# A change to a kernel

A Trainium2 kernel in raw Bass. Each change is traced through the code before it is run; then its result is given, and at the end why.

## The inputs

From the reference program:

~~~python
kernel_name = 'mk_flamingo_gated_d1_seqx_r8_277a4f'
~~~

The reference program's inputs, by name, type and shape:

~~~text
x: float32 [8, 256, 256]
ctx_2048: float32 [8, 64, 256]
g_xattn: float32 [1]
g_ffn: float32 [1]
L0_xattn_ln_w: float32 [256]
L0_xattn_ln_b: float32 [256]
L0_xattn_wq: float32 [2048, 256]
L0_xattn_wq_scale: float32 []
L0_xattn_q_in_scale: float32 [256]
L0_xattn_wqx: float32 [2048, 256]
L0_xattn_wqx_scale: float32 []
L0_xattn_qx_in_scale: float32 [256]
L0_xattn_wk: float32 [1024, 256]
L0_xattn_wk_scale: float32 []
L0_xattn_k_in_scale: float32 [256]
L0_xattn_wv: float32 [1024, 256]
L0_xattn_wv_scale: float32 []
L0_xattn_v_in_scale: float32 [256]
L0_xattn_w_kv_x: float32 [2048, 256]
L0_xattn_qln_w: float32 [128]
L0_xattn_qln_b: float32 [128]
L0_xattn_kln_w: float32 [128]
L0_xattn_kln_b: float32 [128]
L0_xattn_qxln_w: float32 [128]
L0_xattn_qxln_b: float32 [128]
L0_xattn_kxln_w: float32 [128]
L0_xattn_kxln_b: float32 [128]
L0_xattn_wproj: float32 [256, 4096]
L0_xattn_proj_w_scale: float32 []
L0_xattn_proj_in_scale: float32 []
L0_xattn_proj_smooth: float32 [4096]
L0_ffn_gate_w: float32 [8, 256]
L0_ffn_w1: float32 [8, 256, 176]
L0_ffn_w3: float32 [8, 256, 176]
L0_ffn_w2: float32 [8, 176, 256]
L0_ffn_sw1: float32 [256, 352]
L0_ffn_sw3: float32 [256, 352]
L0_ffn_sw2: float32 [352, 256]
~~~

## The kernel

This version passes the check below. Parts that the changes do not touch are left out, as marked.

~~~python
import math
from contextlib import ExitStack
import concourse.bass as bass
from concourse import mybir
F32 = mybir.dt.float32
F16 = mybir.dt.float16
BF16 = mybir.dt.bfloat16
U16 = mybir.dt.uint16
ALU = mybir.AluOpType
ACT = mybir.ActivationFunctionType
AX = mybir.AxisListType
P = 128
B, S, SC, H = 8, 256, 64, 256
G, HPG, D = 8, 2, 128
NH = G * HPG
HC = H // P
ST = S // P
E, I, SHARED = 8, 176, 352
# ... lines 19 to 23 left out
CU = 2
UNITS = FC // CU
STEPS = B * G
# ... lines 27 to 30 left out
NT = B * ST
# ... lines 32 to 35 left out
WSCALE = 256.0
Q8 = 1.0 / 256.0
FP8MAX = 448.0 * Q8
PSCALE, VSCALE = 1024.0, 64.0
RNE7 = 1.5 * 2.0 ** 30
HOLDS = 3
FRONT_G = 2
TAIL_G = 6
WQ, WQX, WK, WKX, WVX, WV, WB = 0, 256, 512, 640, 768, 896, 1024
# ... lines 45 to 50 stand in the diff
def build(nc, x, wallT, wpT, w1T, w3T, w2s, gateT, ctxT, vecs, scal, ident, expert_rows, out):
    ctx = ExitStack()
    with ctx:
        def sb(name, shape, dt):
# ... lines 55 to 62 stand in the diff
        stage = sb("stage", [P, 2, HC, WB], F32)
        vec = sb("vec", [P, NVEC], F32)
        scl = sb("scl", [P, 8], F32)
        idt = sb("idt", [P, P], F32)
        qmap = sb("qmap", [P, 4], F32)
# ... lines 68 to 96 left out
        zf = sb("zf", [P, ST, H], F32)
        lnT = z
# ... lines 99 to 101 left out
        raw = sb("raw", [P, 2, NU, D], F32)
        sq = sb("sq", [P, 2, NU, D], F32)
        ss = sb("ss", [P, 2, NU], F32)
        var = sb("var", [P, 2, NU], F32)
# ... lines 106 to 124 stand in the diff
        assert 3 * WF + EC * P <= HC * G * WB
# ... lines 126 to 131 left out
        UW = CU * P
        UN = HC * UW + HC * UW + CU * H
        fstage = [sq_flat[:, 0:UN], raw_flat[:, 0:UN]]
        q_flat = qT[:, :, :, :, :].rearrange("p a k h s -> p a (k h s)")
# ... lines 136 to 143 stand in the diff
        small = sq_flat[:, UN:UN + 8 * te]
# ... lines 145 to 150 left out
        ld_w = [sem("ld_w0"), sem("ld_w1")]
        ld_ffn = [sem("ld_ffn0"), sem("ld_ffn1")]
        exps_set, tanh_done, consts = sem("exps_set"), sem("tanh_done"), sem("consts")
        w_summed, w_scaled, w_centred, w_hi_done, w_lo_done = (sem("w_" + n) for n in (
            "summed", "scaled", "centred", "hi_done", "lo_done"))
        ctx_hi_done = sem("ctx_hi_done")
# ... lines 157 to 170 stand in the diff
        f_stored = [sem("f_stored0"), sem("f_stored1")]
        def done(eng, s, step):
            if isinstance(step, int) and step < 0:
                return
            eng.wait_ge(s, step + 1)
        def live(step, steps=STEPS):
            return not isinstance(step, int) or 0 <= step < steps
        def tile(buf, i):
# ... lines 179 to 184 stand in the diff
        def unit_parts(u, w1, w3, w2):
# ... lines 186 to 190 left out
            s0, d0 = 2 * HC * UW, u * CU * H
# ... lines 192 to 197 left out
        def _(sp):
            xt = x.rearrange("(t p) h -> p t h", p=P)
            sp.dma_start(xs[:, 0:ST, :], xt[:, 0:ST, :]).then_inc(ld_x0, 16)
# ... lines 201 to 215 stand in the diff
                    dst = fstage[u % 2][:, k * HC * UW:(k + 1) * HC * UW].rearrange("p (c n) -> p c n", c=HC)[:, :, 0:n]
                    sp.dma_start(dst, srcw[:, u * UW:u * UW + n].rearrange("(c p) n -> p c n", p=P)).then_inc(ld_ffn[u % 2], 16)
            def load_down(u):
                for j in range(u * CU, u * CU + CU):
                    rows = min(P, IT - j * P)
# ... lines 221 to 236 stand in the diff
                load_down(u)
# ... lines 238 to 246 left out
        def _(pe):
            def split3(o, lh, ll, rh, rl_, start=True, stop=True):
                nc.tensor.matmul(o, lh, rh, start=start, stop=False)
                nc.tensor.matmul(o, lh, rl_, start=False, stop=False)
                return nc.tensor.matmul(o, ll, rh, start=False, stop=stop)
            def proj(o, kind, rows, col, n):
                for c in range(HC):
                    l = xq[:, kind, c, rows]
# ... lines 255 to 261 stand in the diff
                                                   idt[:, :])
                last.then_inc(s, 1)
            def tick(b, g):
                n0 = b * G + g
                wcol = g * WB
                def par(lag):
                    return (g - lag) % 2
# ... lines 269 to 288 left out
                def project_q(n, t):
                    o, s = (A0, mm_q0) if t == 0 else (A1, mm_q1)
                    if t == 0:
                        done(pe, fr_xq, b)
                        if isinstance(b, int):
                            pe.wait_ge(w_lo_done, g + 1)
# ... lines 295 to 304 stand in the diff
                    last.then_inc(s, 1)
# ... lines 306 to 312 left out
                def project_x(n):
                    done(pe, fr_cx, b)
                    done(pe, a_q1, n)
                    for c in range(HC):
                        wh, wl = (w[:, c, wcol + WKX:wcol + WV] for w in (w_hi, w_lo))
                        ch, cl = (x_[:, c, :, :].rearrange("p a n -> p (a n)") for x_ in (cx_hi, cx_lo))
# ... lines 319 to 379 stand in the diff
                        done(pe, d_x1, b - 2 if g < LAGS else b - 1)
                    for j in range(2 * HPG):
                        for t in range(ST):
                            row = (j // HPG) * NH + og * HPG + j % HPG
                            last = nc.tensor.matmul(JB[:, t * H:(t + 1) * H], cq[:, p, j, t * P:(t + 1) * P], wp[:, row, :],
                                                    start=(og == 0 and j == 0 and t == 0),
                                                    stop=(og == G - 1 and j == 2 * HPG - 1), skip_group_check=True)
# ... lines 387 to 450 stand in the diff
            for g in range(G):
                tick(0, g)
# ... lines 453 to 455 left out
            def logits(t0, t1, bank):
                for t in range(t0, t1):
                    r = slice(t * P, (t + 1) * P)
                    for c in range(HC):
                        last = split3(bank[:, t * E:(t + 1) * E], zT_hi[:, c, r], zT_lo[:, c, r], gate_hi[:, c, :],
                                      gate_lo[:, c, :], start=(c == 0), stop=(c == HC - 1))
                return last
# ... lines 463 to 466 left out
            def ffn_up(blk, j, weights_next=False):
# ... lines 468 to 488 left out
                up((A0, A1)[j % 2], w1_hi, w1_lo).then_inc(f_h, 1)
                done(pe, f_a, m - 2)
                up(A1 if first and j == 0 else (S0, S1)[j % 2], w3_hi, w3_lo, weights_next).then_inc(f_g, 1)
            def ffn_down(m, j, blk=0):
                n = P if j < FC - 1 else FLAST
# ... lines 494 to 504 stand in the diff
                    begin, end = j == 0 and t % 2 == 0, j == FC - 1
# ... lines 506 to 556 left out
        def _(act):
# ... lines 558 to 567 stand in the diff
            def scale(k):
                act.wait_ge(ld_w[k % 2], 16 * (k // 2 + 1))
# ... lines 570 to 582 left out
            def tick(b, g):
                n0 = b * G + g
                def par(lag):
                    return (g - lag) % 2
# ... lines 587 to 603 left out
                def read_x(n, p):
# ... lines 605 to 608 left out
                    nc.scalar.activation(vx_hi[:, g, :], A1[:, D:2 * D], ACT.Copy, scale=VSCALE / WSCALE).then_inc(a_x, 1)
                def key_maps(n, p):
# ... lines 611 to 635 stand in the diff
                    for j in range(HPG * ST):
                        last = nc.scalar.activation(probx[:, p, j, :], S0[:, j * SC:(j + 1) * SC], ACT.Exp,
# ... lines 638 to 677 stand in the diff
                        ffn_tick(0, 3)
# ... lines 679 to 702 stand in the diff
# ... lines 703 to 753 left out
        def _(dve):
# ... lines 755 to 799 left out
            def tail1(tb):
# ... lines 801 to 807 stand in the diff
            def sum_heads(k):
                dve.wait_ge(ld_w[k % 2], 16 * (k // 2 + 1))
# ... lines 810 to 816 left out
            def centre(k, c):
                dve.wait_ge(w_summed, 2 * k + 2)
                for q, (w, m0, n) in enumerate(((WQ, 0, HPG), (WQX, HPG, HPG), (WK, 2 * HPG, 1), (WKX, 2 * HPG + 1, 1))):
                    hd = stage[:, k % 2, c, w:w + n * D].rearrange("p (h d) -> p h d", d=D)
                    mean = msum[:, c, m0:m0 + n].rearrange("p (h o) -> p h o", o=1).to_broadcast([P, n, D])
                    scale = WSCALE if w == WKX else vec[:, C_INS + 2 * q + c:C_INS + 2 * q + c + 1]
# ... lines 823 to 840 left out
            def tick(b, g):
                n0 = b * G + g
                def par(lag):
                    return (g - lag) % 2
                def maxima(n, p, k):
# ... lines 846 to 848 left out
                    if k == 0:
# ... lines 850 to 861 stand in the diff
                    nc.vector.scalar_tensor_tensor(v_lo[:, g, :, :], ov[:, :, 1, :], vscale[:, 0:1], v_hi[:, g, :, :], ALU.mult,
                                                   ALU.subtract).then_inc(d_v, 1)
                def low_vx(n):
                    done(dve, a_x, n)
# ... lines 866 to 875 stand in the diff
                    done(dve, g_u, n - 2)
                    nc.vector.tensor_reduce(ss[:, p, 0:UK], sq[:, p, 0:UK, :], AX.X, ALU.add).then_inc(d_ssq, 1)
# ... lines 878 to 881 left out
                def variances(n, p):
                    done(dve, a_x, n)
                    nc.vector.tensor_reduce(ss[:, p, UK:NU], sq[:, p, UK:NU, :], AX.X, ALU.add).then_inc(d_ss, 1)
                    done(dve, d_ss, n)
                    nc.vector.scalar_tensor_tensor(var[:, p, UK:NU], ss[:, p, UK:NU], 1.0 / D, epsw[:, UK:NU], ALU.mult, ALU.add
                                                   ).then_inc(d_var, 1)
# ... lines 888 to 893 stand in the diff
                    nc.vector.tensor_scalar(cq[:, p, :, :], yb[:, p, :, :], FP8MAX, -FP8MAX, ALU.min, ALU.max).then_inc(d_clip, 1)
                    done(dve, d_clip, n)
                    bits = cq[:, p, :, :].bitcast(U16)
                    nc.vector.tensor_scalar(bits, bits, RNE7, RNE7, ALU.add, ALU.subtract).then_inc(d_rnd, 1)
# ... lines 898 to 900 left out
                tail = live(n0) and live(b - 1, B)
                preps = prep_at.get(g, ()) if isinstance(b, int) and b == 0 else ()
                if isinstance(n0, int) and n0 >= STEPS:
                    if g == 0:
                        for k in range(2): read_q(n0 - 1, par(1), k)
# ... lines 906 to 917 stand in the diff
                        maxima(n0 - 1, par(1), 2)
                        round_out(n0 - 4, par(4))
# ... lines 920 to 932 stand in the diff
# ... lines 933 to 937 left out
                if tail and g == LAGS: residual(b - 1)
# ... lines 939 to 948 stand in the diff
# ... lines 949 to 952 left out
# ... lines 953 to 961 stand in the diff
# ... lines 962 to 968 left out
                    if g == G - 1:
                        done(dve, mm_x, n0)
# ... lines 971 to 977 stand in the diff
            front1(0)
            nc.vector.memset(raw[:, :, UKX, :], 0.0)
# ... lines 980 to 1042 left out
            def best(k_, t0, t1, k):
# ... lines 1044 to 1049 left out
                src = lg[:, r, :] if k == 0 else rest
# ... lines 1051 to 1059 left out
            def weights(k_, t0, t1):
# ... lines 1061 to 1072 left out
                nc.vector.tensor_tensor(cw2[:, r, E:2 * E], w, cwh[:, r, :], ALU.subtract).then_inc(f_cw, 1)
            def ffn_tick(blk, j):
                m = blk * FC + j
                n = P if j < FC - 1 else FLAST
# ... lines 1077 to 1083 stand in the diff
                            last.then_inc(f_out, 1)
# ... lines 1085 to 1131 left out
        def _(pool):
# ... lines 1133 to 1147 left out
            def tail(tb):
# ... lines 1149 to 1151 left out
            def prepare(k):
                pool.wait_ge(w_hi_done, k + 1)
                w = slice(k * WB, (k + 1) * WB)
                nc.gpsimd.tensor_tensor(w_lo[:, :, w], stage[:, k % 2, :, :], w_hi[:, :, w], ALU.subtract).then_inc(w_lo_done, 1)
            def tick(b, g):
                n0 = b * G + g
                def par(lag):
# ... lines 1159 to 1169 stand in the diff
                    done(pool, s_var, n)
                    rsqrt(rstd[:, p, u], var[:, p, u], w).then_inc(s_rstd, 1)
                    done(pool, s_rstd, n)
                    nc.gpsimd.tensor_tensor(raw[:, p, u, :], raw[:, p, u, :],
                                            rstd[:, p, u].rearrange("p (u o) -> p u o", o=1).to_broadcast([P, w, D]),
                                            ALU.mult).then_inc(s_done, 1)
# ... lines 1176 to 1181 stand in the diff
                if g == 1 and live(n0): front(b + 1, 1)
                for k in preps[-1:]:
                    prepare(k)
                if live(n0):
                    if g == 0: front(b + 1, 0)
                    if g == LAGS and live(b - 1, B): tail(b - 1)
# ... lines 1188 to 1200 left out
            def ffn_tick(blk, j):
                m = blk * FC + j
                n = P if j < FC - 1 else FLAST
# ... lines 1204 to 1211 stand in the diff
                ffn_tick(0, j)
# ... lines 1213 to 1219 left out
def kernel(**inputs):
# ... lines 1221 to 1242 left out
    arrays = {
# ... lines 1244 to 1246 left out
        "w2s": np.concatenate([ffn("sw2")[:C0 * P], ffn("w2").reshape(E * I, H), ffn("sw2")[C0 * P:]], axis=0),
        "gateT": ffn("gate_w").T, "ctxT": a["ctx_2048"].reshape(B * SC, H).T, "vecs": vecs, "scal": scal,
# ... lines 1249 to 1255 stand in the diff
    r = run_bass_kernel_spmd(nc, [arrays], core_ids=[0])
    return r.results[0]["out"].reshape(B, S, H)
~~~

## The check

Each version is built for the chip and then run in the instruction-level simulator with its race detector on. The run must end, and the outputs must be finite and agree with the reference within bounds. A version can fail by a data race, a semaphore race, a deadlock, NaN or inf, wrong values, a read of memory that it has not written, or a refusal by the build. The simulator fills memory that was never written with NaN and refuses most reads of bytes that still belong to an earlier tile.

## Change 1, to the kernel above

~~~diff
--- before.py
+++ after.py
@@ -45,6 +45,10 @@
 NORM = 6
 UQ, UK, UKX, NU = 0, ST * 2 * HPG, ST * 2 * HPG + ST, ST * 2 * HPG + ST + 1
 KT = S + SC
+PJ = HPG * ST
+PSELF = ST * PJ * P
+PCOLS = 2 * PSELF + 2 * PJ * SC
+PX0 = 2 * PSELF // P
 C_LNW, C_LNB, C_INS, C_QW, C_KW, C_QXW, C_KXW, C_SM = 0, 2, 4, 12, 14, 16, 18, 20
 NVEC = C_SM + 2 * NH
 S_WQ, S_WQX, S_WK, S_WV, S_PIN, S_PW, S_GX, S_GF = range(8)
@@ -55,8 +59,8 @@
             return ctx.enter_context(nc.sbuf_tensor(name, shape, dt))
         def sem(name):
             return ctx.enter_context(nc.semaphore(name))
-        A0, A1, T0, T1, S0, S1, VB, JB = (ctx.enter_context(nc.psum_tensor(n, [P, 512], F32))
-                                          for n in ("A0", "A1", "T0", "T1", "S0", "S1", "VB", "JB"))
+        A0, A1, T0, XB, S0, S1, VB, JB = (ctx.enter_context(nc.psum_tensor(n, [P, 512], F32))
+                                          for n in ("A0", "A1", "T0", "XB", "S0", "S1", "VB", "JB"))
         w_hi = sb("w_hi", [P, HC, G * WB], F16)
         w_lo = sb("w_lo", [P, HC, G * WB], F16)
         wp = sb("wp", [P, 2 * NH, H], F16)
@@ -106,19 +110,20 @@
         rstd = sb("rstd", [P, 2, NU], F32)
         qT = sb("qT", [P, 2, 2, HPG, S], F32)
         kT = sb("kT", [P, 2, KT], F32)
-        prob = sb("prob", [P, 2, HPG * ST, S], F32)
+        prob = sb("prob", [P, 2, ST, HPG * ST, P], F32)
         probx = sb("probx", [P, 2, HPG * ST, SC], F32)
         nmx = sb("nmx", [P, 2, 8], F32)
         lsum = sb("lsum", [P, 2, 8], F32)
         rl = sb("rl", [P, 2, 8], F32)
-        pT = sb("pT", [P, 2, 5, HPG * S], F16)
+        psrc = sb("psrc", [P, 2, PCOLS], F16)
+        pT = sb("pT", [P, 2, PCOLS // P, P], F16)
         v_hi = sb("v_hi", [P, G, ST, D], F16)
         v_lo = sb("v_lo", [P, G, ST, D], F16)
         vx_hi = sb("vx_hi", [P, G, D], F16)
         vx_lo = sb("vx_lo", [P, G, D], F16)
         yb = sb("yb", [P, 2, 2 * HPG, S], BF16)
         cq = yb[:, :, :, :].bitcast(F16)
-        ctx_f = prob[:, 0, :, :].rearrange("p a s -> p (a s)").rearrange("p (c n) -> p c n", c=HC)
+        ctx_f = prob[:, 0, :, :, :].rearrange("p k j s -> p (k j s)").rearrange("p (c n) -> p c n", c=HC)
         zT_hi, zT_lo = (stage[:, k, :, :].rearrange("p c n -> p (c n)").bitcast(F16).rearrange("p (c n) -> p c n", c=HC)
                         for k in range(2))
         WF = HC * FC * P
@@ -136,8 +141,7 @@
         act_s = q_flat[:, 0, :].rearrange("p (k n) -> p k n", k=2)
         act_a = q_flat[:, 1, :].rearrange("p (k n) -> p k n", k=2)
         act_b = zq[:, :, :, :].rearrange("p k c s -> p (k c s)").bitcast(F32).rearrange("p (k n) -> p k n", k=2)
-        a_hi = pT[:, 0, 0:3, :]
-        a_lo = pT[:, 1, 0:3, :]
+        a_hi, a_lo = (pT[:, k, 0:12, :].rearrange("p (k a) s -> p k (a s)", k=3) for k in range(2))
         yout = v_lo[:, :, :, :].rearrange("p g t d -> p (g t d)").bitcast(F32)[:, 0:BT * H].rearrange("p (t h) -> p t h", h=H)
         cwT = v_hi[:, :, :, :].rearrange("p g t d -> p (g t d)")[0:2 * E, 0:NT * P]
         te = NT * E
@@ -157,14 +161,15 @@
         fr_st, fr_var, fr_rs, fr_sub, fr_z1, fr_z2, fr_T, fr_ln, fr_y, fr_q, fr_xq, fr_cx = (sem("fr_" + n) for n in (
             "st", "var", "rs", "sub", "z1", "z2", "T", "ln", "y", "q", "xq", "cx"))
         ta_st, ta_var, ta_rs, ta_sub, ta_z, ta_T, ta_hi, ta_lo = (sem("ta_" + n) for n in ("st", "var", "rs", "sub", "z", "T", "hi", "lo"))
-        mm_q0, mm_q1, mm_kv, mm_x, mm_qT, mm_qxT, mm_kT, mm_s0, mm_s1, mm_sx, mm_p0, mm_p1, mm_px, mm_core, mm_xo_half, \
-            mm_xo, mm_out = (sem("mm_" + n) for n in "q0 q1 kv x qT qxT kT s0 s1 sx p0 p1 px core xo_half xo out".split())
-        a_q0, a_q1, a_kv, a_x, a_kT, a_e0, a_e1, a_ex, a_p0, a_p1, a_px, a_core, a_xo = (
-            sem("a_" + n) for n in "q0 q1 kv x kT e0 e1 ex p0 p1 px core xo".split())
-        d_v, d_vx, d_ss, d_var, d_qT, d_qxT, d_m0, d_m1, d_mx, d_rl, d_p0, d_p1, d_px, d_clip, d_rnd, d_cq, d_x1 = (
-            sem("d_" + n) for n in "v vx ss var qT qxT m0 m1 mx rl p0 p1 px clip rnd cq x1".split())
-        d_ssq, d_varq = sem("d_ssq"), sem("d_varq")
-        g_rstdq, g_uq, g_rstd, g_u, g_norm = (sem("g_" + n) for n in "rstdq uq rstd u norm".split())
+        mm_q0, mm_q1, mm_kv, mm_x, mm_qT, mm_qxT, mm_kT, mm_s0, mm_s1, mm_sx, mm_core, mm_xo, mm_out = (
+            sem("mm_" + n) for n in "q0 q1 kv x qT qxT kT s0 s1 sx core xo out".split())
+        ld_pT = sem("ld_pT")
+        a_q0, a_q1, a_kv, a_x, a_kT, a_e0, a_e1, a_ex, a_ph, a_core, a_xo = (
+            sem("a_" + n) for n in "q0 q1 kv x kT e0 e1 ex ph core xo".split())
+        d_v, d_vx, d_ss, d_var, d_qT, d_qxT, d_m0, d_m1, d_mx, d_rl, d_clip, d_rnd, d_cq, d_x1 = (
+            sem("d_" + n) for n in "v vx ss var qT qxT m0 m1 mx rl clip rnd cq x1".split())
+        d_ssq, d_varq, d_ls = sem("d_ssq"), sem("d_varq"), sem("d_ls")
+        g_rstdq, g_uq, g_rstd, g_u, g_norm, g_pl = (sem("g_" + n) for n in "rstdq uq rstd u norm pl".split())
         f_whi, f_wlo, f_lgm, f_lgr, f_lg, f_rt, f_ex, f_cwm, f_cw, f_cwT, f_cwTs, f_h, f_g, f_bc, f_silu, f_a, f_b, f_ahi, \
             f_alo, f_y, f_out = (sem("f_" + n) for n in (
                 "whi wlo lgm lgr lg rt ex cwm cw cwT cwTs h g bc silu a b ahi alo y out").split())
@@ -179,6 +184,8 @@
             return buf[:, i, :] if isinstance(i, int) else buf[:, bass.ds(i, 1), :].rearrange("p a h -> p (a h)")
         def cols(buf, start, n):
             return buf[:, :, start:start + n] if isinstance(start, int) else buf[:, :, bass.ds(start, n)]
+        def pair(p):
+            return psrc[:, p, 2 * PSELF:].rearrange("p (j k c) -> p j k c", k=2, c=SC)
         prep_at = {0: (1, 2)} | {g: (g + 2,) for g in range(1, G - 2)}
         def routed(j):
             return C0 <= j < C0 + EC
@@ -201,15 +208,29 @@
             sp.dma_start(vec[:, :], vecs).then_inc(ld_vec, 16)
             sp.dma_start(scl[:, :], scal.to_broadcast([P, 8])).then_inc(ld_vec, 16)
             sp.dma_start(idt[:, :], ident).then_inc(ld_vec, 16)
-            for k in range(G):
+            def load_stage(k):
+                if k >= 2:
+                    sp.wait_ge(w_lo_done, k - 1)
+                sp.dma_start(stage[:, k % 2, :, :], wallT[:, k * WB:(k + 1) * WB].rearrange("(c p) n -> p c n", p=P)
+                             ).then_inc(ld_w[k % 2], 16)
+            def flip(n, p):
+                done(sp, g_pl, n)
+                done(sp, mm_xo, n - 2)
+                sp.nop()
+                sp.dma_start_transpose(pT[:, p, :, :], psrc[:, p, :]).then_inc(ld_pT, 16)
+            for k in range(G - 1):
                 if k == 2:
                     sp.dma_start(ctx_f, ctxT.rearrange("(c p) n -> p c n", p=P)).then_inc(ld_ctx, 16)
                     sp.dma_start(gate_f[:, :, :], gateT.rearrange("(c p) e -> p c e", p=P)).then_inc(ld_ctx, 16)
                     sp.dma_start(xs[:, ST:B * ST, :], xt[:, ST:B * ST, :]).then_inc(ld_x, 16)
-                if k >= 2:
-                    sp.wait_ge(w_lo_done, k - 1)
-                sp.dma_start(stage[:, k % 2, :, :], wallT[:, k * WB:(k + 1) * WB].rearrange("(c p) n -> p c n", p=P)
-                             ).then_inc(ld_w[k % 2], 16)
+                load_stage(k)
+            flip(0, 0)
+            load_stage(G - 1)
+            for n in range(1, G):
+                flip(n, n % 2)
+            with sp.Fori(1, B - 1) as b:
+                for g in range(G):
+                    flip(b * G + g, g % 2)
             def load_up(u):
                 n = min(UW, IT - u * UW)
                 for k, srcw in enumerate((w1T, w3T)):
@@ -221,16 +242,22 @@
                     c0 = 2 * HC * UW + (j % CU) * H
                     sp.dma_start(fstage[u % 2][0:rows, c0:c0 + H], w2s[j * P:j * P + rows, :]).then_inc(ld_ffn[u % 2], 16)
             assert 2 * HC * UW <= NU * D
+            for n in range(STEPS - G, STEPS - 4):
+                flip(n, n % 2)
             sp.wait_ge(d_ss, STEPS - 1)
             load_up(0)
+            flip(STEPS - 4, 0)
             sp.wait_ge(mm_kT, STEPS - 1)
             load_up(1)
             sp.wait_ge(mm_x, STEPS)
             sp.dma_start(sel, expert_rows).then_inc(ld_rows, 16)
             sp.wait_ge(d_ss, STEPS)
             load_down(0)
+            flip(STEPS - 3, 1)
             sp.wait_ge(mm_kT, STEPS)
             load_down(1)
+            flip(STEPS - 2, 0)
+            flip(STEPS - 1, 1)
             for u in range(2, UNITS):
                 sp.wait_ge(f_wlo, u - 1)
                 load_up(u)
@@ -255,7 +282,7 @@
                     nc.tensor.matmul(o, l, w_hi[:, c, col:col + n], start=(c == 0), stop=False)
                     last = nc.tensor.matmul(o, l, w_lo[:, c, col:col + n], start=False, stop=(c == HC - 1))
                 return last
-            def transpose_tokens(src, s, bank=A1):
+            def transpose_tokens(src, s, bank=XB):
                 for c in range(HC):
                     for t in range(ST):
                         last = nc.tensor.transpose(bank[:, c * S + t * P:c * S + (t + 1) * P], src[:, t, c * P:(c + 1) * P],
@@ -295,10 +322,6 @@
                         done(pe, d_v, n - 1)
                     else:
                         done(pe, d_vx, n - 1)
-                        if g == FRONT_G + 1:
-                            done(pe, fr_ln, b + 1)
-                        if g == TAIL_G + 1:
-                            done(pe, ta_lo, b - 1)
                     r = slice(t * P, (t + 1) * P)
                     for k, w in enumerate((WQ, WQX)):
                         last = proj(o[:, k * HPG * D:(k + 1) * HPG * D], k, r, wcol + w, HPG * D)
@@ -319,61 +342,36 @@
                         last = split3(A1[:, 0:2 * D], ch, cl, wh, wl, start=(c == 0), stop=(c == HC - 1))
                     last.then_inc(mm_x, 1)
                 def transpose_q(n, p, k):
-                    o, s = (T1, mm_qT) if k == 0 else (T0, mm_qxT)
                     if k == 0:
                         done(pe, g_uq, n)
-                        done(pe, d_p1, n - 3)
+                        done(pe, a_kT, n - 1)
                     else:
-                        done(pe, d_px, n - 3)
+                        done(pe, d_qT, n)
                     for h in range(HPG):
                         for t in range(ST):
-                            last = nc.tensor.transpose(o[:, h * S + t * P:h * S + (t + 1) * P],
+                            last = nc.tensor.transpose(T0[:, h * S + t * P:h * S + (t + 1) * P],
                                                        raw[:, p, UQ + t * 2 * HPG + k * HPG + h, :], idt[:, :])
-                    last.then_inc(s, 1)
+                    last.then_inc((mm_qT, mm_qxT)[k], 1)
                 def transpose_k(n, p):
                     done(pe, g_u, n)
-                    done(pe, d_qT, n)
+                    done(pe, d_qxT, n)
                     for t in range(ST):
-                        nc.tensor.transpose(T1[:, t * P:(t + 1) * P], raw[:, p, UK + t, :], idt[:, :])
-                    nc.tensor.transpose(T1[:, S:KT], raw[0:SC, p, UKX, :], idt[0:SC, 0:SC]).then_inc(mm_kT, 1)
-                def transpose_p(n, p, k):
-                    o, s = (T0, mm_p0) if k == 0 else (T1, mm_p1)
-                    if k == 0:
-                        done(pe, g_norm, n)
-                        if live(n + 2):
-                            done(pe, d_qxT, n + 2)
-                        else:
-                            done(pe, d_px, n - 1)
-                    elif live(n + 2):
-                        done(pe, a_kT, n + 2)
-                    else:
-                        done(pe, d_p1, n - 1)
-                    for j in range(HPG * ST):
-                        last = nc.tensor.transpose(o[:, j * P:(j + 1) * P], prob[:, p, j, k * P:(k + 1) * P], idt[:, :])
-                    last.then_inc(s, 1)
-                def transpose_px(n, p):
-                    done(pe, d_p0, n)
-                    for h in range(HPG):
-                        both = probx[:, p, h * ST:(h + 1) * ST, :].rearrange("p t c -> p (t c)")
-                        last = nc.tensor.transpose(T0[:, h * P:(h + 1) * P], both, idt[:, :])
-                    last.then_inc(mm_px, 1)
+                        nc.tensor.transpose(T0[:, t * P:(t + 1) * P], raw[:, p, UK + t, :], idt[:, :])
+                    nc.tensor.transpose(T0[:, S:KT], raw[0:SC, p, UKX, :], idt[0:SC, 0:SC]).then_inc(mm_kT, 1)
                 def pv_core(n, p, vg):
-                    done(pe, d_p0, n); done(pe, d_p1, n)
-                    done(pe, a_xo, n - 1)
+                    pe.wait_ge(ld_pT, (n + 1) * 16)
+                    done(pe, a_core, n - 1)
                     for t in range(ST):
-                        last = split3(VB[:, :], v_hi[:, vg, t, :], v_lo[:, vg, t, :], pT[:, p, t, :], pT[:, p, ST + t, :],
+                        hi, lo = (pT[:, p, k * 2 * PJ + t * PJ:k * 2 * PJ + (t + 1) * PJ, :].rearrange("p j s -> p (j s)")
+                                  for k in range(2))
+                        last = split3(VB[:, :], v_hi[:, vg, t, :], v_lo[:, vg, t, :], hi, lo,
                                       start=(t == 0), stop=(t == ST - 1))
                     last.then_inc(mm_core, 1)
-                def pv_cross(n, p, vg, t):
-                    if t == 0:
-                        done(pe, d_px, n)
-                        done(pe, a_core, n)
-                    else:
-                        done(pe, mm_xo_half, n)
-                    r = slice(t * SC, (t + 1) * SC)
-                    o = VB[:, :].rearrange("p (h t s) -> p h t s", h=HPG, t=ST)[:, :, t, :]
-                    hi, lo = (pT[r, p, 4, i * HPG * P:(i + 1) * HPG * P] for i in range(2))
-                    split3(o, vx_hi[r, vg, :], vx_lo[r, vg, :], hi, lo).then_inc((mm_xo_half, mm_xo)[t], 1)
+                def pv_cross(n, p, vg):
+                    done(pe, a_xo, n - 1)
+                    both = pT[:, p, PX0:PX0 + PJ, :].rearrange("p j s -> p (j s)")
+                    nc.tensor.matmul(XB[:, :], vx_hi[:, vg, :], both, start=True, stop=False)
+                    nc.tensor.matmul(XB[:, :], vx_lo[0:SC, vg, :], both[0:SC], start=False, stop=True).then_inc(mm_xo, 1)
                 def project_out(n, p, og):
                     done(pe, d_cq, n)
                     if og == 0:
@@ -387,64 +385,55 @@
                     last.then_inc(mm_out, 1)
                 if isinstance(n0, int) and n0 >= STEPS:
                     if g == 0:
-                        pv_cross(n0 - 5, par(5), (g - 5) % G, 1)
+                        transpose_q(n0 - 1, par(1), 0)
                         done(pe, ta_lo, B - 2)
                         done(pe, d_v, STEPS - 1)
-                        logits(0, 5, A0)
-                        for k in range(2): transpose_q(n0 - 1, par(1), k)
+                        logits(0, 7, A0)
+                        transpose_q(n0 - 1, par(1), 1)
+                        logits(7, NT - ST, A0).then_inc(f_lgm, 1)
                         scores_cross(n0 - 2, par(2))
-                        logits(5, NT - ST, A0).then_inc(f_lgm, 1)
-                        transpose_p(n0 - 3, par(3), 0)
                         transpose_k(n0 - 1, par(1))
                         pv_core(n0 - 4, par(4), (g - 4) % G)
-                        transpose_p(n0 - 3, par(3), 1)
-                        transpose_px(n0 - 3, par(3))
+                        pv_cross(n0 - 4, par(4), (g - 4) % G)
                         for h in range(HPG): scores_self(n0 - 1, par(1), h)
                         project_out(n0 - 5, par(5), (g - 5) % G)
-                        for t in range(ST): pv_cross(n0 - 4, par(4), (g - 4) % G, t)
                         scores_cross(n0 - 1, par(1))
                         ffn_up(0, 0)
                         return
-                    if g == 1: transpose_p(n0 - 3, par(3), 0)
-                    if g == 2: transpose_px(n0 - 3, par(3))
-                    if live(n0 - 4): pv_core(n0 - 4, par(4), (g - 4) % G)
-                    if g == 1:
-                        transpose_p(n0 - 3, par(3), 1)
-                        transpose_px(n0 - 3, par(3))
+                    if live(n0 - 4):
+                        pv_core(n0 - 4, par(4), (g - 4) % G)
+                        pv_cross(n0 - 4, par(4), (g - 4) % G)
                     project_out(n0 - 5, par(5), (g - 5) % G)
-                    if live(n0 - 4):
-                        for t in range(ST): pv_cross(n0 - 4, par(4), (g - 4) % G, t)
-                    if g == 1:
-                        for k in range(2): transpose_p(n0 - 2, par(2), k)
                     if g <= C0 + 1: ffn_up(0, g)
                     return
                 if live(n0): project_q(n0, 0)
-                if live(n0 - 5): pv_cross(n0 - 5, par(5), (g - 5) % G, 1)
                 if live(n0 - 1): transpose_q(n0 - 1, par(1), 0)
+                if g == FRONT_G and live(n0):
+                    done(pe, fr_z2, b + 1)
+                    done(pe, a_xo, n0 - 5)
+                    transpose_tokens(z, fr_T)
+                if g == TAIL_G and live(n0) and live(b - 1, B):
+                    done(pe, ta_z, b - 1)
+                    done(pe, a_xo, n0 - 5)
+                    transpose_tokens(zf, ta_T)
+                if live(n0): project_q(n0, 1)
                 if live(n0 - 1): transpose_q(n0 - 1, par(1), 1)
-                if live(n0): project_q(n0, 1)
                 if live(n0): project_kv(n0)
-                if live(n0 - 3): transpose_p(n0 - 3, par(3), 0)
+                if live(n0 - 4): pv_core(n0 - 4, par(4), (g - 4) % G)
                 if live(n0): project_x(n0)
                 if live(n0 - 1): transpose_k(n0 - 1, par(1))
                 if live(n0 - 2): scores_cross(n0 - 2, par(2))
-                if live(n0 - 4): pv_core(n0 - 4, par(4), (g - 4) % G)
-                if live(n0 - 3): transpose_p(n0 - 3, par(3), 1)
-                if live(n0 - 3): transpose_px(n0 - 3, par(3))
-                if g == FRONT_G and live(n0):
-                    done(pe, d_vx, n0)
-                    done(pe, fr_z2, b + 1)
-                    transpose_tokens(z, fr_T)
-                if g == TAIL_G and live(n0) and live(b - 1, B):
-                    done(pe, d_vx, n0)
-                    done(pe, ta_z, b - 1)
-                    transpose_tokens(zf, ta_T)
+                if live(n0 - 4):
+                    if g == FRONT_G:
+                        done(pe, fr_ln, b + 1)
+                    if g == TAIL_G and live(b - 1, B):
+                        done(pe, ta_lo, b - 1)
+                    pv_cross(n0 - 4, par(4), (g - 4) % G)
                 for h in range(HPG):
                     if live(n0 - 1): scores_self(n0 - 1, par(1), h)
                 if isinstance(n0, int) and n0 == LAGS:
                     pe.wait_ge(ld_wp, 16)
                 if live(n0 - LAGS): project_out(n0 - LAGS, par(LAGS), (g - LAGS) % G)
-                if live(n0 - 4): pv_cross(n0 - 4, par(4), (g - 4) % G, 0)
             pe.wait_ge(ld_vec, 48)
             done(pe, fr_z2, 0)
             transpose_tokens(z, fr_T)
@@ -494,11 +483,11 @@
                 done(pe, f_alo, m)
                 if j == 0:
                     if isinstance(m, int) and m == 0:
-                        done(pe, d_p1, STEPS - 1); done(pe, d_px, STEPS - 1)
+                        done(pe, a_kT, STEPS - 1); done(pe, a_xo, STEPS - 1)
                     else:
                         done(pe, f_out, blk * 2 - 1)
                 for t in range(BT):
-                    o = (T0, T1)[t // 2][:, (t % 2) * H:(t % 2 + 1) * H]
+                    o = (T0, XB)[t // 2][:, (t % 2) * H:(t % 2 + 1) * H]
                     r = slice(t * P, (t + 1) * P)
                     wh, wl = w2_hi[0:n, j * H:(j + 1) * H], w2_lo[0:n, j * H:(j + 1) * H]
                     ah, al = a_hi[0:n, j % 3, r], a_lo[0:n, j % 3, r]
@@ -558,10 +547,10 @@
             def front_ln(fb):
                 done(act, fr_T, fb)
                 for c in range(HC):
-                    last = nc.scalar.activation(lnT[:, c, :], A1[:, c * S:(c + 1) * S], ACT.Identity,
+                    last = nc.scalar.activation(lnT[:, c, :], XB[:, c * S:(c + 1) * S], ACT.Identity,
                                                 bias=vec[:, C_LNB + c:C_LNB + c + 1], scale=vec[:, C_LNW + c:C_LNW + c + 1])
                 last.then_inc(fr_ln, 1)
-            def tail_high(tb, bank=A1):
+            def tail_high(tb, bank=XB):
                 done(act, ta_T, tb)
                 nc.scalar.activation(cols(zT_hi, tb * S, S), bank[:, :].rearrange("p (c s) -> p c s", c=HC), ACT.Copy
                                      ).then_inc(ta_hi, 1)
@@ -611,25 +600,23 @@
                     done(act, mm_kT, n)
                     done(act, mm_sx, n - 2)
                     for k, w in ((slice(0, S), C_KW), (slice(S, KT), C_KXW)):
-                        last = nc.scalar.activation(kT[:, p, k], T1[:, k], ACT.Identity, bias=vec[:, w + 1:w + 2],
+                        last = nc.scalar.activation(kT[:, p, k], T0[:, k], ACT.Identity, bias=vec[:, w + 1:w + 2],
                                                     scale=vec[:, w:w + 1])
                     last.then_inc(a_kT, 1)
-                def high_p(n, p, k):
-                    o, s, r = ((T0, mm_p0, a_p0), (T1, mm_p1, a_p1), (T0, mm_px, a_px))[k]
-                    done(act, s, n)
-                    done(act, mm_xo if k == 2 else mm_core, n - 2)
-                    n_ = HPG * P if k == 2 else HPG * S
-                    nc.scalar.activation(pT[:, p, 4 if k == 2 else k, 0:n_], o[:, 0:n_], ACT.Copy, scale=PSCALE).then_inc(r, 1)
+                def high_p(n, p):
+                    done(act, g_norm, n)
+                    act.wait_ge(ld_pT, (n - 1) * 16) if not isinstance(n, int) or n >= 2 else None
+                    nc.scalar.activation(psrc[:, p, 0:PSELF], prob[:, p, :, :, :].rearrange("p k j s -> p (k j s)"), ACT.Copy)
+                    nc.scalar.activation(pair(p)[:, :, 0, :], probx[:, p, :, :], ACT.Copy).then_inc(a_ph, 1)
                 def exp_self(n, p, h):
                     o, s, r = (S1, d_m0, a_e0) if h == 0 else (S0, d_m1, a_e1)
                     done(act, s, n)
                     if h == 0:
-                        done(act, d_rl, n - 2)
-                        done(act, mm_px, n - 2)
+                        done(act, g_pl, n - 2)
                     for t in range(ST):
                         j = h * ST + t
-                        last = nc.scalar.activation(prob[:, p, j, :], o[:, t * S:(t + 1) * S], ACT.Exp, bias=nmx[:, p, j:j + 1],
-                                                    accum_out=lsum[:, p, j:j + 1])
+                        last = nc.scalar.activation(prob[:, p, :, j, :], o[:, t * S:(t + 1) * S].rearrange("p (k s) -> p k s", s=P),
+                                                    ACT.Exp, bias=nmx[:, p, j:j + 1], accum_out=lsum[:, p, j:j + 1])
                     last.then_inc(r, 1)
                 def exp_cross(n, p):
                     done(act, d_mx, n)
@@ -638,40 +625,33 @@
                                                     bias=nmx[:, p, 4 + j:5 + j], accum_out=lsum[:, p, 4 + j:5 + j])
                     last.then_inc(a_ex, 1)
                 def scale_out(n, p, k, og):
-                    s, r = ((mm_core, a_core), (mm_xo, a_xo))[k]
+                    o, s, r = ((VB, mm_core, a_core), (XB, mm_xo, a_xo))[k]
                     done(act, s, n)
                     if k == 0:
                         done(act, mm_out, n - 2)
                     for h in range(HPG):
                         col = k * NH + og * HPG + h
-                        last = nc.scalar.activation(yb[:, p, k * HPG + h, :], VB[:, h * S:(h + 1) * S], ACT.Copy,
+                        last = nc.scalar.activation(yb[:, p, k * HPG + h, :], o[:, h * S:(h + 1) * S], ACT.Copy,
                                                     scale=rsm[:, col:col + 1])
                     last.then_inc(r, 1)
                 if isinstance(n0, int) and n0 >= STEPS:
                     if g == 0:
-                        scale_out(n0 - 5, par(5), 1, (g - 5) % G)
                         ffn_high(0)
+                        high_p(n0 - 3, par(3))
+                        key_maps(n0 - 1, par(1))
                         exp_cross(n0 - 2, par(2))
-                        high_p(n0 - 3, par(3), 0)
-                        key_maps(n0 - 1, par(1))
-                        scale_out(n0 - 4, par(4), 0, (g - 4) % G)
-                        for k in (2, 1): high_p(n0 - 3, par(3), k)
+                        for k in range(2): scale_out(n0 - 4, par(4), k, (g - 4) % G)
                         for h in range(HPG): exp_self(n0 - 1, par(1), h)
-                        scale_out(n0 - 4, par(4), 1, (g - 4) % G)
+                        high_p(n0 - 2, par(2))
                         exp_cross(n0 - 1, par(1))
                         ffn_tick(0, 0)
                     if g == 1:
-                        high_p(n0 - 3, par(3), 0)
-                        scale_out(n0 - 4, par(4), 0, (g - 4) % G)
-                        for k in (2, 1): high_p(n0 - 3, par(3), k)
+                        for k in range(2): scale_out(n0 - 4, par(4), k, (g - 4) % G)
                         ffn_high(1)
-                        scale_out(n0 - 4, par(4), 1, (g - 4) % G)
-                        for k in range(2): high_p(n0 - 2, par(2), k)
+                        high_p(n0 - 2, par(2))
                     if g == 2:
-                        high_p(n0 - 3, par(3), 2)
-                        scale_out(n0 - 4, par(4), 0, (g - 4) % G)
+                        for k in range(2): scale_out(n0 - 4, par(4), k, (g - 4) % G)
                         ffn_tick(0, 1)
-                        scale_out(n0 - 4, par(4), 1, (g - 4) % G)
                     if g == 3:
                         ffn_tick(0, 2)
                         for k in range(2): scale_out(n0 - 4, par(4), k, (g - 4) % G)
@@ -679,24 +659,22 @@
                     return
                 preps = prep_at.get(g, ()) if isinstance(b, int) and b == 0 else ()
                 if live(n0): read_q(n0, par(0), 0)
-                if live(n0 - 5): scale_out(n0 - 5, par(5), 1, (g - 5) % G)
+                if live(n0 - 3): high_p(n0 - 3, par(3))
+                if g == FRONT_G and live(n0):
+                    front_ln(b + 1)
+                if g == TAIL_G and live(n0) and live(b - 1, B):
+                    tail_high(b - 1)
                 if live(n0): read_q(n0, par(0), 1)
                 for k in preps[:-1]:
                     high(k)
                 for k in preps[-1:]:
                     scale(k)
                 if live(n0): read_kv(n0, par(0))
-                if live(n0 - 3): high_p(n0 - 3, par(3), 0)
+                if live(n0 - 4): scale_out(n0 - 4, par(4), 0, (g - 4) % G)
                 if live(n0): read_x(n0, par(0))
                 if live(n0 - 1): key_maps(n0 - 1, par(1))
                 if live(n0 - 2): exp_cross(n0 - 2, par(2))
-                if live(n0 - 4): scale_out(n0 - 4, par(4), 0, (g - 4) % G)
-                if live(n0 - 3): high_p(n0 - 3, par(3), 2)
-                if live(n0 - 3): high_p(n0 - 3, par(3), 1)
-                if g == FRONT_G and live(n0):
-                    front_ln(b + 1)
-                if g == TAIL_G and live(n0) and live(b - 1, B):
-                    tail_high(b - 1)
+                if live(n0 - 4): scale_out(n0 - 4, par(4), 1, (g - 4) % G)
                 for k in preps[-1:]:
                     high(k)
                 for h in range(HPG):
@@ -801,7 +779,7 @@
                 done(dve, d_x1, tb)
                 hold()
                 statistics(lambda t: tile(xs, tb * ST + t), bst2, mv2, ve2, tb * 2, ta_st, ta_var)
-            def tail_low(tb, bank=A1):
+            def tail_low(tb, bank=XB):
                 done(dve, ta_hi, tb)
                 nc.vector.tensor_tensor(cols(zT_lo, tb * S, S), bank[:, :].rearrange("p (c s) -> p c s", c=HC),
                                         cols(zT_hi, tb * S, S), ALU.subtract).then_inc(ta_lo, 1)
@@ -850,12 +828,6 @@
                         done(dve, a_ex, n - 2)
                     nc.vector.tensor_reduce(nmx[:, p, j:j + rows], o[:, 0:rows * w].rearrange("p (r w) -> p r w", w=w), AX.X,
                                             ALU.max, negate=True).then_inc(r, 1)
-                def low_p(n, p, k):
-                    o, s, r = ((T0, a_p0, d_p0), (T1, a_p1, d_p1), (T0, a_px, d_px))[k]
-                    n_ = HPG * P if k == 2 else HPG * S
-                    hi, lo = (pT[:, p, 4, 0:n_], pT[:, p, 4, n_:2 * n_]) if k == 2 else (pT[:, p, k, :], pT[:, p, ST + k, :])
-                    done(dve, s, n)
-                    nc.vector.scalar_tensor_tensor(lo, o[:, 0:n_], PSCALE, hi, ALU.mult, ALU.subtract).then_inc(r, 1)
                 def low_v(n):
                     done(dve, a_kv, n)
                     ov = A0[:, :].rearrange("p (t k d) -> p t k d", k=2, d=D)
@@ -866,10 +838,10 @@
                     nc.vector.scalar_tensor_tensor(vx_lo[:, g, :], A1[:, D:2 * D], VSCALE / WSCALE, vx_hi[:, g, :], ALU.mult,
                                                    ALU.subtract).then_inc(d_vx, 1)
                 def read_q(n, p, k):
-                    o, s, r = (T1, mm_qT, d_qT) if k == 0 else (T0, mm_qxT, d_qxT)
+                    s, r = (mm_qT, d_qT) if k == 0 else (mm_qxT, d_qxT)
                     done(dve, s, n)
                     done(dve, mm_s1 if k == 0 else mm_sx, n - 2)
-                    nc.vector.tensor_scalar(qT[:, p, k, :, :].rearrange("p h s -> p (h s)"), o[:, :], qmap[:, 2 * k:2 * k + 1],
+                    nc.vector.tensor_scalar(qT[:, p, k, :, :].rearrange("p h s -> p (h s)"), T0[:, :], qmap[:, 2 * k:2 * k + 1],
                                             qmap[:, 2 * k + 1:2 * k + 2], ALU.mult, ALU.add).then_inc(r, 1)
                 def squares_q(n, p):
                     done(dve, a_q1, n)
@@ -888,6 +860,8 @@
                 def sums(n, p):
                     done(dve, a_ex, n)
                     done(dve, g_norm, n - 2)
+                    nc.vector.tensor_scalar(lsum[:, p, :], lsum[:, p, :], 1.0 / PSCALE, None, ALU.mult).then_inc(d_ls, 1)
+                    done(dve, d_ls, n)
                     nc.vector.reciprocal(rl[:, p, :], lsum[:, p, :]).then_inc(d_rl, 1)
                 def round_out(n, p):
                     done(dve, a_xo, n)
@@ -906,12 +880,9 @@
                         maxima(n0 - 2, par(2), 2)
                         ffn_low(0)
                         sums(n0 - 2, par(2))
-                        low_p(n0 - 3, par(3), 0)
                         read_logits(0, 0, NT - ST, A0)
                         round_out(n0 - 5, par(5))
-                        low_p(n0 - 3, par(3), 2)
                         maxima(n0 - 1, par(1), 0)
-                        low_p(n0 - 3, par(3), 1)
                         maxima(n0 - 1, par(1), 1)
                         done(dve, mm_kT, STEPS - 1)
                         best(0, 0, NT - ST, 0)
@@ -920,13 +891,10 @@
                         sums(n0 - 1, par(1))
                     if g == 1:
                         ffn_tick(0, 0)
-                        for k in (0, 2, 1): low_p(n0 - 3, par(3), k)
                         best(0, 0, NT - ST, 1)
-                        for k in range(2): low_p(n0 - 2, par(2), k)
                         ffn_low(1)
                         round_out(n0 - 4, par(4))
                     if g == 2:
-                        low_p(n0 - 3, par(3), 2)
                         ffn_tick(0, 1)
                         round_out(n0 - 4, par(4))
                         weights(0, 0, NT - ST)
@@ -939,10 +907,10 @@
                 if live(n0 - 1): read_q(n0 - 1, par(1), 0)
                 if preps and n0 > 0: sum_heads(preps[-1])
                 if live(n0 - 1): read_q(n0 - 1, par(1), 1)
+                if tail and g == TAIL_G: tail_low(b - 1)
                 if live(n0): squares_q(n0, par(0))
                 if live(n0): low_v(n0)
                 if live(n0): variances_q(n0, par(0))
-                if live(n0 - 3): low_p(n0 - 3, par(3), 0)
                 if live(n0): low_vx(n0)
                 if live(n0 - 2): maxima(n0 - 2, par(2), 2)
                 if live(n0): variances(n0, par(0))
@@ -953,9 +921,7 @@
                 if between and g == G - 1:
                     done(dve, mm_kv, n0)
                     front_xq(b + 1)
-                if live(n0 - 3): low_p(n0 - 3, par(3), 2)
                 if live(n0 - 1): maxima(n0 - 1, par(1), 0)
-                if live(n0 - 3): low_p(n0 - 3, par(3), 1)
                 if live(n0 - 1): maxima(n0 - 1, par(1), 1)
                 if between:
                     if isinstance(n0, int) and n0 == 0:
@@ -971,7 +937,6 @@
                         front_cx(b + 1)
                 if tail:
                     if g == LAGS: tail1(b - 1)
-                    if g == TAIL_G: tail_low(b - 1)
             nc.vector.memset(euler[:, :], math.e)
             nc.vector.memset(mhalf[:, :], -0.5).then_inc(exps_set, 1)
             dve.wait_ge(ld_x0, 16)
@@ -1077,7 +1042,7 @@
                 def finish(ob):
                     done(dve, f_y, ob * FC + FC - 1)
                     for t in range(BT):
-                        o = (T0, T1)[t // 2][:, (t % 2) * H:(t % 2 + 1) * H]
+                        o = (T0, XB)[t // 2][:, (t % 2) * H:(t % 2 + 1) * H]
                         last = nc.vector.scalar_tensor_tensor(yout[:, t, :], o, gates[:, 3:4], tile(xs, ob * BT + t),
                                                               ALU.mult, ALU.add)
                         if t % (BT // 2) == BT // 2 - 1:
@@ -1159,11 +1124,19 @@
                     return (g - lag) % 2
                 def normalise_p(n, p):
                     done(pool, d_rl, n)
-                    for buf, c0, w in ((prob, 0, S), (probx, 4, SC)):
-                        last = nc.gpsimd.tensor_tensor(
-                            buf[:, p, :, :], buf[:, p, :, :],
-                            rl[:, p, c0:c0 + 4].rearrange("p (j o) -> p j o", o=1).to_broadcast([P, 4, w]), ALU.mult)
-                    last.then_inc(g_norm, 1)
+                    nc.gpsimd.tensor_tensor(
+                        prob[:, p, :, :, :], prob[:, p, :, :, :],
+                        rl[:, p, 0:PJ].rearrange("p (o j i) -> p o j i", o=1, i=1).to_broadcast([P, ST, PJ, P]), ALU.mult)
+                    nc.gpsimd.tensor_tensor(
+                        probx[:, p, :, :], probx[:, p, :, :],
+                        rl[:, p, PJ:2 * PJ].rearrange("p (j o) -> p j o", o=1).to_broadcast([P, PJ, SC]), ALU.mult
+                        ).then_inc(g_norm, 1)
+                def low_p(n, p):
+                    done(pool, a_ph, n)
+                    nc.gpsimd.tensor_tensor(psrc[:, p, PSELF:2 * PSELF], prob[:, p, :, :, :].rearrange("p k j s -> p (k j s)"),
+                                            psrc[:, p, 0:PSELF], ALU.subtract)
+                    nc.gpsimd.tensor_tensor(pair(p)[:, :, 1, :], probx[:, p, :, :], pair(p)[:, :, 0, :], ALU.subtract
+                                            ).then_inc(g_pl, 1)
                 def normalise_u(n, p, keys):
                     u, s_var, s_rstd, s_done = (slice(UK, NU), d_var, g_rstd, g_u) if keys else (slice(0, UK), d_varq, g_rstdq, g_uq)
                     w = u.stop - u.start
@@ -1176,6 +1149,7 @@
                 preps = prep_at.get(g, ()) if isinstance(b, int) and b == 0 else ()
                 for k in preps[:-1]:
                     prepare(k)
+                if live(n0 - 3): low_p(n0 - 3, par(3))
                 if live(n0):
                     for keys in (False, True): normalise_u(n0, par(0), keys)
                 if live(n0 - 2): normalise_p(n0 - 2, par(2))
@@ -1204,8 +1178,8 @@
                 done(pool, f_ahi, m)
                 nc.gpsimd.tensor_tensor(a_lo[0:n, j % 3, :], act_b[0:n, j % 2, :], a_hi[0:n, j % 3, :], ALU.subtract
                                         ).then_inc(f_alo, 1)
-            tick(B, 0)
-            tick(B, 1)
+            for g in range(3):
+                tick(B, g)
             exps(0, 0, NT - ST)
             done(pool, mm_core, STEPS - 1)
             for j in range(FC):
@@ -1249,7 +1223,7 @@
         "ident": np.eye(P, dtype=np.float32), "expert_rows": rows,
     }
     arrays = {k: np.ascontiguousarray(v) for k, v in arrays.items()}
-    nc = bacc.Bacc("TRN2", target_bir_lowering=False, num_devices=1)
+    nc = bacc.Bacc("TRN2", target_bir_lowering=False, num_devices=1, dynamic_dma_scratch_size=8192)
     args = [nc.dram_tensor(k, v.shape, mb.dt.from_np(v.dtype), kind="ExternalInput").ap() for k, v in arrays.items()]
     out = nc.dram_tensor("out", (B * S, H), mb.dt.float32, kind="ExternalOutput").ap()
     build(nc, *args, out)
~~~

### Trace

1. Hunks in order.
 - Constants: PJ = 4, PSELF = 1024, PCOLS = 2560, PX0 = 16.
 - PSUM bank T1 becomes XB.
 - `prob` becomes [P,2,2,4,128]. `psrc` is added. `pT` becomes [P,2,20,128]. `ctx_f`, `a_hi` and `a_lo` get new views.
 - Semaphores mm_p*, a_p*, d_p*, mm_xo_half go; ld_pT, a_ph, g_pl, d_ls come.
 - SP: `flip(n, p)` transposes psrc into pT, interleaved with stage and FFN loads.
 - PE: T0 serves all q/k transposes. `pv_cross` uses XB once per step. Front and tail transposes move to XB and earlier in the tick.
 - ACT: `high_p`, `exp_self`, `scale_out` and their order. DVE: low_p leaves, `sums` scales by 1/PSCALE, `tail_low` moves. Pool: `low_p` is added, and three drain ticks.
 - DMA scratch becomes 8192.

2. Layout. psrc high columns are (k j s), so transpose block k*4+j holds keys on partitions and queries in columns. `pv_core` for t=1 takes high blocks 4..7 and low blocks 12..15. Each slice is 4*128 = 512 columns in (h, t, s) order, as `scale_out` reads it. The cross blocks are 16..19: `pair(p)` puts high in columns 0..63 and low in 64..127 of each block. The first cross matmul multiplies vx_hi on 128 rows. The removed code read vx_hi rows `slice(t * SC, ...)` for t=1, so rows 64..127 hold the duplicate. The product is vx_hi*(hi+lo) + vx_lo*hi, which is right.

3. Scale. lsum/1024 and then the reciprocal give 1024/l, so prob reaches at most about 1024, within fp16. This equals the old `scale=PSCALE`. d_ls orders the two DVE instructions.

4. Operands. The transpose moves 2-byte data to SBUF from SP, 128 partitions wide. Pool touches only SBUF. The matmuls write 512 fp32 columns, one bank. These are legal by the Trainium skill's DMA transpose and PSUM rules.

5. T0 reuse. `transpose_q` k=0 waits a_kT n-1, k=1 waits d_qT n, and `transpose_k` waits d_qxT n. Each reader is finished before the next writer. DVE's read_q 0 precedes read_q 1, and read_q(n,1) needs mm_sx n-2 from an earlier tick, so no cycle arises.

6. XB reuse. At g=2 of b=0 the front transposes write XB, and the fr_ln wait is skipped because n0-4 = -2. Can pv_cross(0) in tick 4 overwrite it early? pv_core(0) waits ld_pT, behind g_pl 0, behind a_ph 0, and ACT issues high_p(0) in tick 3 after front_ln in tick 2. ACT is strict FIFO and a_ph comes from completion, so that chain closes it. In later blocks `done(pe, fr_ln, b + 1)` and `done(pe, ta_lo, b - 1)` stand before pv_cross, and `done(pe, a_xo, n0 - 5)` stands before both token transposes.

7. Removed waits. fr_ln and ta_lo left project_q t=1, but the tick no longer transposes tokens into A1. exp_self dropped d_rl n-2 and mm_px n-2; g_pl n-2 follows a_ph, g_norm and d_rl, and covers the last reads of prob and probx.

8. Start-up. Stages 0..6 load before flip(0). Stage 6 needs w_lo_done >= 5, from prepare(4) in tick 2. flip(0) needs low_p(0) in tick 3. Stage 7 needs w_lo_done >= 6 from prepare(5) in tick 3 and is used in tick 5. There is no cycle.

9. Drain. Flips cover 0, 1..7, the loop 8..55, 56..59, then 60, 61, 62, 63. high_p(61) and (62) are in ACT's drain tick 0 and (63) in tick 1. Pool low_p 61, 62, 63 are in drain ticks 0, 1, 2. flip(61) waits mm_xo 59, and load_down(1) waits mm_kT 64 from PE drain tick 0, which does not wait for ffn_high(1). a_hi/a_lo use 12*128 = 1536 columns, and Pool waits mm_core 63. The first ffn_down waits a_kT 63 and a_xo 63. No deadlock is found in the printed lines.

10. psrc and pT buffers. flip(n) waits g_pl n and mm_xo n-2, so pT[p] is free. high_p(n) waits ld_pT >= 16(n-1), meant as flip n-2 complete. This holds only if that count identifies flips 0..n-2.

11. Does it? All flips increment the one semaphore ld_pT by 16. Take n=0 and 1. flip(1) needs g_pl 1 and the stage 7 issue. g_pl 1 needs a_ph 1. high_p(1) needs g_norm 1, while its ld_pT wait is skipped for n < 2. None of these waits for flip(0) to finish. `done(sp, mm_xo, -1)` is void. So flips 0 and 1 may both be in flight while pv_core(0) waits ld_pT >= 16.

12. Middle trip, n=20. flip(21) needs mm_xo 19, which implies ld_pT >= 320, flips 0..19. It also needs g_pl 21, behind high_p(21), which waits ld_pT >= 320 as well. flip(20) is in neither chain. pv_core(20) waits ld_pT >= 336, and high_p(22), which rewrites psrc[0], waits the same 336. Increments of flip(20) or flip(21) can both contribute. At the end, flip(63) follows flip(62) with only mm_xo 61 and g_pl 63; high_p(63) waits 62*16 = 992, flips 0..61. The overlap is open there too.

13. Does the common SP queue order them? The Trainium skill on DMA says completion is not FIFO per issuing engine, and that two DMAs in flight sharing one semaphore let a wait pass before the earlier one has landed. It also says DMAs through one engine are unordered without a completion wait. The `sp.nop()` is a sequencer instruction and waits for no data. Both transposes come from one stream, so the crossbar corruption rule does not apply, but that orders no semaphore increments. ld_w[k % 2] differs: load k waits w_lo_done for k-2, which implies the earlier load on that semaphore was consumed.

14. Space. psrc adds 2*2560*2 = 10240 bytes per partition; the scratch gives back 8192 if the former size was 16384. Net growth is 2048 bytes. The remaining allocations are left out, so the total cannot be formed.

15. Weighing. Values, bank reuse and the drain hold up in the printed lines. The defect found is ld_pT: intermediate counts are awaited while two transposes may be outstanding. The ambiguous wait is the cause, and stale pT reads would follow from it, so a semaphore race is the likeliest first report. Doubt remains over whether the detector treats transposes on one queue as ordered.

Verdict before the run: it fails with a semaphore race (chance of passing: 40 in 100).

### Result

The version failed with a semaphore race.

~~~text
SemaphoreRace: SP (I-78) increments semaphore 152:ld_pT from 16 to 32 and is not ordered after PE (I-585)'s wait for it >= 16, which can be met by SP (I-73) (incremented it to 16) and also by this update: on hardware the wait may pass after either.
~~~

## Trying a fix

Steps 11 to 13 already found this: I-73 is flip(0), I-78 flip(1), I-585 pv_core(0)'s wait for 16 on `ld_pT`. A repair must separate consecutive flips' counts without serialising them, so one semaphore per psrc/pT buffer; high_p's wait needs the same change.

~~~diff
--- before.py
+++ after.py
@@ -164,5 +164,5 @@
         mm_q0, mm_q1, mm_kv, mm_x, mm_qT, mm_qxT, mm_kT, mm_s0, mm_s1, mm_sx, mm_core, mm_xo, mm_out = (
             sem("mm_" + n) for n in "q0 q1 kv x qT qxT kT s0 s1 sx core xo out".split())
-        ld_pT = sem("ld_pT")
+        ld_pT = [sem("ld_pT0"), sem("ld_pT1")]
         a_q0, a_q1, a_kv, a_x, a_kT, a_e0, a_e1, a_ex, a_ph, a_core, a_xo = (
             sem("a_" + n) for n in "q0 q1 kv x kT e0 e1 ex ph core xo".split())
@@ -218,5 +218,5 @@
                 done(sp, mm_xo, n - 2)
                 sp.nop()
-                sp.dma_start_transpose(pT[:, p, :, :], psrc[:, p, :]).then_inc(ld_pT, 16)
+                sp.dma_start_transpose(pT[:, p, :, :], psrc[:, p, :]).then_inc(ld_pT[p], 16)
             for k in range(G - 1):
                 if k == 2:
@@ -360,5 +360,5 @@
                     nc.tensor.transpose(T0[:, S:KT], raw[0:SC, p, UKX, :], idt[0:SC, 0:SC]).then_inc(mm_kT, 1)
                 def pv_core(n, p, vg):
-                    pe.wait_ge(ld_pT, (n + 1) * 16)
+                    pe.wait_ge(ld_pT[p], (n - p + 2) * 8)
                     done(pe, a_core, n - 1)
                     for t in range(ST):
@@ -606,5 +606,5 @@
                 def high_p(n, p):
                     done(act, g_norm, n)
-                    act.wait_ge(ld_pT, (n - 1) * 16) if not isinstance(n, int) or n >= 2 else None
+                    act.wait_ge(ld_pT[p], (n - p) * 8) if not isinstance(n, int) or n >= 2 else None
                     nc.scalar.activation(psrc[:, p, 0:PSELF], prob[:, p, :, :, :].rearrange("p k j s -> p (k j s)"), ACT.Copy)
                     nc.scalar.activation(pair(p)[:, :, 0, :], probx[:, p, :, :], ACT.Copy).then_inc(a_ph, 1)
~~~

On each semaphore flip(n+2) follows pv_core(n)'s wait through `mm_xo` n and high_p(n+2)'s wait through `g_pl` n+2, so no uncounted increment can satisfy either. With p the parity of n, n=20 waits for 176, eleven flips of 16, and high_p(22) for the same 176. The cost is one more semaphore. The risks are loop-expression arithmetic and a data race or wrong value that the first report hid, likely in left-out lines. Chance of passing: 76 in 100.

The patched version passed the check.

The run confirms that the race is gone in the simulator and that the check finds no second fault behind it; the patched version was not run on a chip. The patch cures the fault: each count now belongs to one buffer. Consecutive flips may still overlap, and the cost is one more semaphore. Making each flip wait until the one before it has landed would also order the counts, but would give up that overlap, so keeping the flips unserialised was a choice and not a must (this form was not run). No other printed place needs the same mend. The `pv_core` and `high_p` edits were not tested separately.

## Why change 1 failed

The deciding rule is in the Trainium skill's DMA page: one transfer's 16 arrives as partial increments, completion is not FIFO per issuing engine, and two transfers in flight on one semaphore can pass a wait early. Before the change ACT and DVE wrote `pT`, and their own semaphores, such as `d_p0`, counted finished instructions. A chip could read stale `pT` bytes or overwrite `psrc` under a running transpose (not run).

The trace in hindsight. Steps 11 to 13 decided it, and the recount of step 12 holds: 320 covers flips 0..19, and `high_p(63)` waits 992 = 62 * 16. The result settles step 15's doubt: the detector does not order the increments of one transpose before those of the next on the SP queue. The no-deadlock view of step 9 rested on printed lines only, and the failing run stopped at the race; the patched version ran to its end with the same order of flips, which supports that view. The space total of step 14 was left open; the build, which did not refuse the version, settles it.

To carry over. When a change moves work to DMAs that count on one semaphore, check for each wait that every DMA which it does not count is issued only after that wait, or only after all the DMAs that it counts have landed. Sharing the issuing queue does not give that order.
